# A change to a kernel

A Trainium2 kernel in raw Bass for eight cores. Each change is traced through the code before it is run; then its result is given, and at the end why.

## The inputs

From the reference program:

~~~python
kernel_name = 'mk_flamingo_gated_d4_seqx_r8_5a6b1c'
~~~

The reference program's inputs, by name, type and shape, before any split over the cores:

~~~text
x: float32 [8, 56, 256]
ctx_2048: float32 [8, 1500, 256]
mask_BxS2_ik0: int32 [8, 1500]
mask_BxS2_bf1: bool [8, 1500]
g_xattn: float32 [4]
g_ffn: float32 [4]
L0_xattn_Wq: float32 [256, 256]
L0_xattn_bq: float32 [256]
L0_xattn_Wk: float32 [256, 256]
L0_xattn_bk: float32 [256]
L0_xattn_Wv: float32 [256, 256]
L0_xattn_bv: float32 [256]
L0_xattn_Wo: float32 [256, 256]
L0_xattn_bo: float32 [256]
L0_xattn_ln_gamma: float32 [256]
L0_xattn_ln_beta: float32 [256]
L0_xattn_residual_scale: float32 []
L0_ffn_w_gate_router: float32 [8, 256]
L0_ffn_w_gate_proj: float32 [8, 96, 256]
L0_ffn_w_up_proj: float32 [8, 96, 256]
L0_ffn_w_down_proj: float32 [8, 256, 96]
L1_xattn_Wq: float32 [256, 256]
L1_xattn_Wk: float32 [256, 64]
L1_xattn_Wv: float32 [256, 64]
L1_xattn_Wo: float32 [256, 256]
L1_ffn_gate_w: float32 [32, 256]
L1_ffn_Wg: float32 [32, 96, 256]
L1_ffn_Wu: float32 [32, 96, 256]
L1_ffn_Wd: float32 [32, 256, 96]
L2_xattn_Wq: float32 [256, 256]
L2_xattn_Wg: float32 [256, 256]
L2_xattn_bg: float32 [256]
L2_xattn_Wkv: float32 [512, 256]
L2_xattn_Wo: float32 [256, 256]
L2_ffn_W_router: float32 [256, 8]
L2_ffn_We_gate: float32 [8, 256, 176]
L2_ffn_We_up: float32 [8, 256, 176]
L2_ffn_We_down: float32 [8, 176, 256]
L2_ffn_Ws_gate: float32 [256, 352]
L2_ffn_Ws_up: float32 [256, 352]
L2_ffn_Ws_down: float32 [352, 256]
L3_xattn_Wq: float32 [256, 256]
L3_xattn_bq: float32 [256]
L3_xattn_Wkv: float32 [256, 512]
L3_xattn_bkv: float32 [512]
L3_xattn_Wp: float32 [256, 256]
L3_xattn_bp: float32 [256]
L3_ffn_wa: float32 [256, 16]
L3_ffn_rg: float32 [16, 256, 128]
L3_ffn_rgb: float32 [16, 128]
L3_ffn_rw1: float32 [16, 256, 128]
L3_ffn_rb1: float32 [16, 128]
L3_ffn_rw2: float32 [16, 128, 256]
L3_ffn_rb2: float32 [16, 256]
L3_ffn_sg: float32 [2, 256, 128]
L3_ffn_sgb: float32 [2, 128]
L3_ffn_sw1: float32 [2, 256, 128]
L3_ffn_sb1: float32 [2, 128]
L3_ffn_sw2: float32 [2, 128, 256]
L3_ffn_sb2: float32 [2, 256]
~~~

## The kernel

This version passes the check below. Parts that the changes do not touch are left out, as marked.

~~~python
import math
import numpy as np
import concourse.bass as bass
from concourse import mybir
from contextlib import ExitStack
FP32 = mybir.dt.float32
BF16 = mybir.dt.bfloat16
U32 = mybir.dt.uint32
I32 = mybir.dt.int32
U8 = mybir.dt.uint8
U16 = mybir.dt.uint16
ALU = mybir.AluOpType
ACT = mybir.ActivationFunctionType
X_AXIS = mybir.AxisListType.X
XY_AXES = mybir.AxisListType.XY
N_CORES = 8
B, S, D = 8, 56, 256
TP = 64
P2 = 2 * TP
T = 1500
KP, KN = 125, 12
KC = 500
H, HD = 16, 16
KT = D // 128
EPS_LN = 1e-5
ROUND = 12582912.0
BANK = 512
def wait(engine, semaphore, value):
    if value > 0:
        engine.wait_ge(semaphore, value)
# ... lines 31 to 35 left out
    def sb(self, name, shape, dt=FP32):
        return (self.region or self.kept).enter_context(self.nc.sbuf_tensor(name, shape, dt))
    def sem(self, name):
        return self.kept.enter_context(self.nc.semaphore(name))
    def link(self, instruction):
        self.dve_steps += 1
        instruction.then_inc(self.dve_step, 1)
        self.nc.vector.wait_ge(self.dve_step, self.dve_steps)
# ... lines 44 to 49 left out
        self.P, self.name, self.stack = P, name, ExitStack()
    def sb(self, name, shape, dt=FP32):
        return self.stack.enter_context(self.P.nc.sbuf_tensor(f"{self.name}_{name}", shape, dt))
# ... lines 53 to 56 left out
        self.P = P
        P.x, P.xn = P.sb("x", [P2, D]), P.sb("xn", [P2, D])
        P.xnT = P.sb("xnT", [128, KT, P2])
        P.norm_stats, P.norm_mean_var = P.sb("norm_stats", [P2, 6]), P.sb("norm_mean_var", [P2, 2])
        P.norm_var_eps, P.norm_sd, P.norm_rstd = P.sb("norm_var_eps", [P2, 1]), P.sb("norm_sd", [P2, 1]), P.sb("norm_rstd", [P2, 1])
        P.ident, P.pair_sum = P.sb("ident", [128, 128]), P.sb("pair_sum", [128, 128])
        P.ident16 = P.sb("ident16", [128, 128], BF16)
        P.consts = P.sb("consts", [128, 4 + 32 + 2 + 1])
        P.head_mask, P.iota, P.half_mask, P.row3 = P.consts[:, 0:4], P.consts[:, 4:36], P.consts[:, 36:38], P.consts[:, 38:39]
        P.table_trials = P.sb("table_trials", [1, 32])
        self.raw = P.sb("raw_gates", [128, 9])
        P.gates = P.sb("gates", [128, 9])
        P.x_loaded, P.consts_loaded = P.sem("x_loaded"), P.sem("consts_loaded")
        P.ident16_ready, P.gates_done = P.sem("ident16_ready"), P.sem("gates_done")
        P.ctx_loaded = P.sem("ctx_loaded")
        P.x_done, P.dve_step = P.sem("x_done"), P.sem("dve_step")
        P.norm_var, P.norm_std, P.norm_xn = P.sem("norm_var"), P.sem("norm_std"), P.sem("norm_xn")
        P.norm_turned, P.xnT_ready = P.sem("norm_turned"), P.sem("xnT_ready")
    def sync(self, sp):
        P = self.P
# ... lines 77 to 83 left out
        P = self.P
# ... lines 85 to 87 left out
        P, nc = self.P, self.P.nc
# ... lines 89 to 97 left out
        self.P, self.n = P, stage + 1
        self.turned = [P.ps[:, 7 - c, 0:P2] for c in range(KT)]
    def vector(self, dve):
        P, nc, n = self.P, self.P.nc, self.n
# ... lines 102 to 114 left out
        P, nc, n = self.P, self.P.nc, self.n
# ... lines 116 to 120 left out
        P, nc, n = self.P, self.P.nc, self.n
# ... lines 122 to 124 left out
        P, nc, n = self.P, self.P.nc, self.n
# ... lines 126 to 135 left out
        self.P, self.early_pairs = P, early_pairs
        P.weights = self
        self.early = [self.slot(r) for r in range(self.SHARED)]
        self.late = list(self.early)
        P.w_loaded = [P.sem(f"w_loaded{r}") for r in range(self.EARLY_RING)]
        P.up_done, P.down_done = P.sem("up_done"), P.sem("down_done")
    def slot(self, r):
        sb = self.P.sb
# ... lines 144 to 148 left out
        self.keys, self.x3 = keys, x3
# ... lines 150 to 162 left out
        P = self.P
# ... lines 164 to 178 left out
class Ffn:
    UP_BANKS, LEAD = (0, 1, 7, 5), 2
    UP_RING = len(UP_BANKS)
    def __init__(self, P, k, first, E, n, F, routing, per, biased=False):
        self.P, self.k, self.first, self.E, self.n, self.F = P, k, first, E, n, F
# ... lines 184 to 186 left out
        sb = lambda name, shape, dt=FP32: P.sb(f"f{k}_{name}", shape, dt)
# ... lines 188 to 208 left out
        self.turn_ps = [P.ps[0:F, 2 + b, 0:P2] for b in range(2)]
# ... lines 210 to 212 left out
        P, k = self.P, self.k
# ... lines 214 to 218 left out
        P, nc, F, k = self.P, self.P.nc, self.F, self.k
# ... lines 220 to 268 left out
        P, nc, F, k = self.P, self.P.nc, self.F, self.k
# ... lines 270 to 295 left out
        P, nc, E, k, link = self.P, self.P.nc, self.E, self.k, self.P.link
# ... lines 297 to 313 left out
    def route(self, dve):
        P, nc, E, k, link = self.P, self.P.nc, self.E, self.k, self.P.link
# ... lines 316 to 363 left out
        by_copy = self.w_blk[:].rearrange("p (i t) -> p i t", t=2)
# ... lines 365 to 370 left out
class Xattn0:
    HH, HQ, VW, NB, RING = 8, 4, 32, 4, 3
    def __init__(self, P):
        self.P = P
        self.norm = Norm(P, 0)
        sb, sem = lambda name, *a: P.sb("x0_" + name, *a), lambda name: P.sem("x0_" + name)
# ... lines 377 to 385 left out
        self.score_done, self.clip_done, self.exp_done, self.pv_done = sem("score_done"), sem("clip_done"), sem("exp_done"), sem("pv_done")
        self.num_done, self.den_done, self.taken, self.o_done = sem("num_done"), sem("den_done"), sem("taken"), sem("o_done")
        self.var_ready, self.std_ready = sem("var_ready"), sem("std_ready")
        self.score_ps = [P.ps[:, 3 + 2 * p:5 + 2 * p, :] for p in range(2)]
        self.out_ps = P.ps[:, 7, :]
    N_LOADS = 11
    def allocate(self):
        P = self.P
# ... lines 394 to 399 left out
        self.num, self.den, self.rden, self.unit = (s.sb(n, [128, self.NB * S]) for n in ("num", "den", "rden", "unit"))
        self.oT = s.sb("oT", [128, self.NB, TP])
# ... lines 402 to 416 left out
        last = u - self.RING
# ... lines 418 to 421 left out
    def tensor(self, pe, next_layer):
        P, nc = self.P, self.P.nc
# ... lines 424 to 451 left out
        def weigh(n):
            pe.wait_ge(self.exp_done, n + 1)
            for head in range(H):
                g, k = head % self.NB, head // self.NB
                h, r, a = head // self.HH, head // self.HQ % 2, head % self.HQ
                last = nc.tensor.matmul(self.out_ps[self.VW * g:self.VW * (g + 1), k * S:(k + 1) * S], self.v[:, n, head, :],
                                        self.probs[n % 2][:, r, h * self.HQ + a, :], start=(n == 0), stop=(n == KN - 1),
                                        skip_group_check=True)
# ... lines 460 to 481 left out
        P, nc = self.P, self.P.nc
# ... lines 483 to 488 left out
        P, nc = self.P, self.P.nc
# ... lines 490 to 499 left out
        P, nc = self.P, self.P.nc
# ... lines 501 to 524 left out
    def vector(self, dve, keys, next_layer):
        P, nc, link = self.P, self.P.nc, self.P.link
# ... lines 527 to 541 left out
        for n in range(KN):
            dve.wait_ge(self.score_done, n + 1)
            wait(dve, self.exp_done, n - 1)
            nc.vector.tensor_scalar(self.clipped[n % 2][:].rearrange("p h a q -> p h (a q)"), self.score_ps[n % 2][0:KP, :, 0:self.HH * S], -200.0, 200.0,
                                    ALU.max, ALU.min).then_inc(self.clip_done, 1)
        dve.wait_ge(self.pv_done, KN)
        nc.vector.tensor_copy(self.num[:], self.out_ps[:, 0:self.NB * S]).then_inc(self.num_done, 1)
# ... lines 549 to 555 left out
        nc.vector.tensor_tensor(self.oT[:, :, 0:S], self.num[:].rearrange("p (k q) -> p k q", q=S),
                                self.unit[:].rearrange("p (k q) -> p k q", q=S), ALU.mult).then_inc(self.taken, 1)
# ... lines 558 to 563 left out
        nc.vector.tensor_scalar(self.var_eps[:], self.mean_var[:, 1:2], EPS_LN, None, ALU.add).then_inc(self.var_ready, 1)
# ... lines 565 to 569 left out
        nc.vector.scalar_tensor_tensor(P.x[:], delta[:], P.gates[:, 0:1], P.x[:], ALU.mult, ALU.add).then_inc(P.x_done, 1)
class Xattn1:
    G, HG, GD, VW, MASKED, HIDDEN = 4, 4, 64, 32, -2.0 ** 100, -80.0
    PAIRS = 8
# ... lines 574 to 576 left out
    def __init__(self, P):
        self.P = P
        self.norm = Norm(P, 2)
        sb, sem = lambda name, *a: P.sb("x1_" + name, *a), lambda name: P.sem("x1_" + name)
# ... lines 581 to 589 left out
        self.first_done, self.max_done, self.pick_cleared, self.pick_ready = sem("first_done"), sem("max_done"), sem("pick_cleared"), sem("pick_ready")
        self.shift_done, self.shifted = sem("shift_done"), sem("shifted")
        self.score_done, self.exp_done, self.pv_done = sem("score_done"), sem("exp_done"), sem("pv_done")
        self.num_done, self.den_done, self.out_taken, self.o_done = sem("num_done"), sem("den_done"), sem("out_taken"), sem("o_done")
        self.shift_ps, self.out_ps, self.den_ps = P.ps[:, 6, 0:2 * P2], P.ps[:, 7, 0:self.WQ], P.ps[:, 7, 256:256 + self.WQ]
# ... lines 595 to 597 left out
        P = self.P
        s = Scratch(P, "x1")
        self.qx, self.qx_shifted = s.sb("qx", [128, self.HG * TP]), s.sb("qx_shifted", [128, self.HG * TP])
        self.largest, self.pick = s.sb("largest", [P2, 2, self.THIRDS, self.G]), s.sb("pick", [P2, 2, 128])
        self.probs = [s.sb(f"probs{p}", [KP, self.G, self.WQ]) for p in range(2)]
        self.num, self.rden = s.sb("num", [128, self.WQ]), s.sb("rden", [128, self.WQ])
        self.oT = s.sb("oT", [128, self.HG, TP])
# ... lines 605 to 613 left out
    def project(self, pe, c3):
        P, nc = self.P, self.P.nc
# ... lines 616 to 618 left out
        keys = slice(c3 * KC, (c3 + 1) * KC)
        for c in range(KT):
            nc.tensor.matmul(P.ps[:, 1 + c3, 0:KC], self.wk[:, c, :], P.ctxT[:, c, keys], start=(c == 0), stop=False)
        nc.tensor.matmul(P.ps[:, 1 + c3, 0:KC], self.k_pick[:], self.k_rows[:, keys], start=False, stop=True).then_inc(self.proj_done, 1)
    def take_projection(self, act, c3):
        P, nc = self.P, self.P.nc
        act.wait_ge(self.proj_done, c3 + 1)
        nc.scalar.activation(self.kx[:, c3 * KC:(c3 + 1) * KC], P.ps[:, 1 + c3, 0:KC], ACT.Copy).then_inc(self.proj_taken, 1)
    def vector_mask(self, dve):
        nc, link = self.P.nc, self.P.link
# ... lines 629 to 631 left out
        nc.vector.tensor_scalar(self.ebias[:], self.escale[:], -1.0, -self.HIDDEN, ALU.add, ALU.mult).then_inc(self.mask_ready, 1)
# ... lines 633 to 637 left out
    def gpsimd_pick(self, pool):
        nc = self.P.nc
        pool.wait_ge(self.P.x_done, 2)
        nc.gpsimd.memset(self.pick[:], 0.0).then_inc(self.pick_cleared, 1)
# ... lines 642 to 648 left out
    def tensor(self, pe):
        P, nc = self.P, self.P.nc
# ... lines 651 to 657 left out
        for u in range(2 * self.THIRDS * self.G):
            g, c3, t = u % self.G, u // self.G % self.THIRDS, u // self.G // self.THIRDS
            rows = slice(g * 32, (g + 1) * 32)
            if u % 2 == 0:
                wait(pe, self.max_done, u // 2 - 3)
            nc.tensor.matmul(self.bank(u), self.qx[rows, t * P2:(t + 1) * P2], self.kx[rows, c3 * KC:(c3 + 1) * KC], start=True, stop=True).then_inc(self.first_done, 1)
        pe.wait_ge(self.pick_ready, 1)
# ... lines 665 to 669 left out
        def scores(u):
            n, half = divmod(u, 2)
            wait(pe, self.exp_done, u - 2)
# ... lines 673 to 677 left out
            last.then_inc(self.score_done, 1)
        def weigh(n):
            pe.wait_ge(self.exp_done, 2 * n + 2)
# ... lines 681 to 683 left out
            last.then_inc(self.pv_done, 1)
# ... lines 685 to 694 left out
        nc.tensor.matmul(self.den_ps, self.den_pick[:], self.num[:], start=True, stop=True, skip_group_check=True).then_inc(self.den_done, 1)
        pe.wait_ge(self.out_taken, 1)
# ... lines 697 to 700 left out
    def scalar(self, act):
        P, nc = self.P, self.P.nc
        self.norm.scalar(act, ACT.Exp)
        act.wait_ge(self.mask_ready, 1)
        for u in range(2 * KN):
            n, half = divmod(u, 2)
            act.wait_ge(self.score_done, u + 1)
            wait(act, self.pv_done, n - 1)
            nc.scalar.activation(self.probs[n % 2][:, 2 * half:2 * half + 2, :], P.ps[0:KP, 2 * (u % 3):2 * (u % 3) + 2, 0:self.WQ], ACT.Exp,
                                 bias=self.ebias[:, n:n + 1], scale=self.escale[:, n:n + 1]).then_inc(self.exp_done, 1)
    def vector(self, dve):
        P, nc, link = self.P, self.P.nc, self.P.link
# ... lines 713 to 716 left out
        nc.vector.scalar_tensor_tensor(self.qx[:], P.ps[:, 5, 0:self.HG * TP], 0.25, self.q_rows[:], ALU.mult, ALU.add).then_inc(self.q_taken, 1)
        dve.wait_ge(self.pick_cleared, 2)
        for v in range(self.THIRDS * self.G):
            g, c3, t = 2 * v % self.G, 2 * v // self.G % self.THIRDS, 2 * v // self.G // self.THIRDS
            dve.wait_ge(self.first_done, 2 * v + 2)
            nc.vector.tensor_reduce(self.largest[:, t, c3, g:g + 2], P.ps[:, 2 * (v % 4):2 * (v % 4) + 2, 0:KC], X_AXIS, ALU.max).then_inc(self.max_done, 1)
        dve.wait_ge(self.max_done, self.THIRDS * self.G)
        nc.vector.tensor_reduce(self.picked(HD + 3), self.largest[:].rearrange("p t c g -> p t g c"), X_AXIS, ALU.max, negate=True).then_inc(self.pick_ready, 1)
        dve.wait_ge(self.q_taken, 1)
        dve.wait_ge(self.shift_done, 1)
        nc.vector.tensor_tensor(self.qx_shifted[:], self.qx[:], self.shift_ps, ALU.add).then_inc(self.shifted, 1)
        dve.wait_ge(self.pv_done, KN)
        nc.vector.tensor_copy(self.num[:], self.out_ps).then_inc(self.num_done, 1)
        dve.wait_ge(self.den_done, 1)
        link(nc.vector.reciprocal(self.rden[:], self.den_ps))
        nc.vector.tensor_tensor(self.oT[:, :, 0:S], self.num[:].rearrange("p (a q) -> p a q", q=S), self.rden[:].rearrange("p (a q) -> p a q", q=S),
                                ALU.mult).then_inc(self.out_taken, 1)
        dve.wait_ge(self.o_done, 1)
        nc.vector.scalar_tensor_tensor(P.x[:], P.ps[:, 0, 0:D], P.gates[:, 1:2], P.x[:], ALU.mult, ALU.add).then_inc(P.x_done, 1)
class Xattn2:
    RING = 3
    N_LOADS = 6
    def __init__(self, P):
        self.P = P
        self.norm = Norm(P, 4)
        sb, sem = lambda name, *a: P.sb("x2_" + name, *a), lambda name: P.sem("x2_" + name)
# ... lines 743 to 746 left out
        self.kv_done, self.low_done, self.relu_done, self.exp_done = (sem(n) for n in ("kv_done", "low_done", "relu_done", "exp_done"))
# ... lines 748 to 752 left out
        self.out_ps = P.ps[:, 5, 0:4 * TP].rearrange("p (h w t) -> p h w t", h=2, w=2)
    def allocate(self):
        P = self.P
        s = Scratch(P, "x2")
        self.fq, self.lq, self.eq, self.gateT, self.oT = (s.sb(n, [128, 2, TP]) for n in ("fq", "lq", "eq", "gateT", "oT"))
# ... lines 758 to 760 left out
        self.rden = s.sb("rden", [128, 2, TP])
# ... lines 762 to 768 left out
    def tensor(self, pe):
        P, nc = self.P, self.P.nc
        pe.wait_ge(P.x_done, 5)
        pe.wait_ge(self.loaded, 16 * self.N_LOADS)
        def project(n):
            wait(pe, self.v_done, n - 1)
            wait(pe, self.low_done, n - 1)
# ... lines 776 to 810 left out
    def scalar(self, act):
        P, nc = self.P, self.P.nc
# ... lines 813 to 815 left out
        nc.scalar.activation(self.eq[:], self.lq[:], ACT.Exp).then_inc(self.q_exp, 1)
        for n in range(KN):
            r = n % self.RING
            act.wait_ge(self.kv_done, n + 1)
            wait(act, self.fk_done, n - 2)
            nc.scalar.activation(self.pos[r][:], self.k_ps[n % 2], ACT.Relu).then_inc(self.relu_done, 1)
            act.wait_ge(self.low_done, n + 1)
            nc.scalar.activation(self.ek[r][:], self.low[r][:], ACT.Exp).then_inc(self.exp_done, 1)
# ... lines 824 to 828 left out
    def vector(self, dve):
        P, nc, link = self.P, self.P.nc, self.P.link
# ... lines 831 to 837 left out
        nc.vector.tensor_tensor(self.fq[:], self.fq[:], self.eq[:], ALU.add).then_inc(self.fq_ready, 1)
        def features(n):
            r = n % self.RING
            dve.wait_ge(self.relu_done, n + 1)
            dve.wait_ge(self.exp_done, n + 1)
            wait(dve, self.sum_done, n - 2)
            nc.vector.tensor_tensor(self.fk[r][:], self.pos[r][:], self.ek[r][:], ALU.add).then_inc(self.fk_done, 1)
        for n in range(KN):
            r = n % self.RING
            dve.wait_ge(self.kv_done, n + 1)
            wait(dve, self.sum_done, n - 2)
            nc.vector.tensor_copy(self.vx[r][:, :, 0:128], self.v_ps[n % 2].rearrange("p (h d) -> p h d", h=2)).then_inc(self.v_done, 1)
            wait(dve, self.exp_done, n - 2)
# ... lines 851 to 866 left out
        nc.vector.tensor_tensor(self.oT[:], self.rden[:], self.gateT[:], ALU.mult).then_inc(self.out_read, 1)
        dve.wait_ge(self.o_done, 1)
        nc.vector.scalar_tensor_tensor(P.x[:], P.ps[:, 0, 0:D], P.gates[:, 2:3], P.x[:], ALU.mult, ALU.add).then_inc(P.x_done, 1)
class Queries3:
    PAIRS = H // 2
    ROWS = 3 * 2 * HD
    N_LOADS = 3
    def __init__(self, P):
        self.P = P
        self.norm = Norm(P, 6)
        sb, sem = lambda name, *a: P.sb("q3_" + name, *a), lambda name: P.sem("q3_" + name)
        self.wq, self.bq, self.pair_mask = sb("wq", [128, KT, D]), sb("bq", [128, D]), sb("pair_mask", [self.ROWS, P2])
        self.loaded = sem("loaded")
        self.q_done, self.parts_done, self.turned, self.qS_ready = sem("q_done"), sem("parts_done"), sem("turned"), sem("qS_ready")
        self.q_ps, self.turn_ps = P.ps[:, 3, 0:D], P.ps[0:self.ROWS, 5, :].bitcast(BF16)
    def allocate(self):
        P = self.P
        sb = lambda name, *a: P.sb("q3_" + name, *a)
# ... lines 885 to 894 left out
        P, nc = self.P, self.P.nc
# ... lines 896 to 900 left out
    def turn(self, pe):
        P, nc = self.P, self.P.nc
        pe.wait_ge(self.parts_done, 1)
        pe.wait_ge(P.ident16_ready, 1)
        turned = self.turn_ps.rearrange("p (n t) -> p n t", t=TP)
# ... lines 906 to 908 left out
        last.then_inc(self.turned, 1)
    def scalar(self, act):
        self.norm.scalar(act, ACT.Exp)
    def vector(self, dve):
        P, nc, link = self.P, self.P.nc, self.P.link
# ... lines 914 to 930 left out
        dve.wait_ge(self.turned, 1)
        nc.vector.tensor_tensor(self.qS[:], self.turn_ps.rearrange("p (n t) -> p n t", t=P2),
                                self.pair_mask[:].unsqueeze(1).broadcast_to([self.ROWS, self.PAIRS, P2]), ALU.mult).then_inc(self.qS_ready, 1)
class Keys3:
    TILES = 6
    SLABS = B * KN // TILES
# ... lines 937 to 941 left out
    def __init__(self, P, queries):
# ... lines 943 to 954 left out
        self.part1_done, self.part2_done, self.stored = sem("part1_done"), sem("part2_done"), [sem(f"stored{x}") for x in range(3)]
# ... lines 956 to 979 left out
    def sync(self, sp, first_keys):
        def load(s):
            r = s % self.CTX_RING
            wait(sp, self.kv_done, self.TILES * (s - self.CTX_RING + 1))
# ... lines 984 to 1001 left out
    def tensor(self, pe):
        P, nc = self.P, self.P.nc
        def turn(s):
            pe.wait_ge(self.khat_done, s + 1)
            for h in range(2):
                wait(pe, self.part0_done, 2 * (s - 1) + h + 1)
                wait(pe, self.rest_done, 2 * (s - 1) + h + 1)
# ... lines 1009 to 1015 left out
        for s in range(self.SLABS):
            pe.wait_ge(self.ctx_in[s % self.CTX_RING], 16 * (s // self.CTX_RING + 1))
            for j in range(self.TILES):
                t = s * self.TILES + j
                wait(pe, self.kv_taken, t - self.RING + 1)
                bank = self.kv_ps[t % self.RING]
                for c in range(KT):
                    nc.tensor.matmul(bank, self.ctx[s % self.CTX_RING][:, c, j * KP:(j + 1) * KP], self.wkv[:, c, :], start=(c == 0), stop=False,
                                     skip_group_check=True)
                nc.tensor.matmul(bank[:, D:2 * D], self.one_rows[:], self.b_rows[:], start=False, stop=True, skip_group_check=True).then_inc(self.kv_done, 1)
# ... lines 1026 to 1039 left out
    def scalar(self, act):
        P, nc = self.P, self.P.nc
        def first_part(s, h):
            act.wait_ge(self.turn_done, 2 * s + h + 1)
            wait(act, self.stored[0], 16 * s)
            nc.scalar.activation(self.part[0][:, h], self.turn_ps[h], ACT.Copy).then_inc(self.part0_done, 1)
        def second_part(s, h):
            act.wait_ge(self.rest_done, 2 * s + h + 1)
            wait(act, self.stored[1], 16 * s)
            nc.scalar.activation(self.part[1][:, h], self.rest[h][:], ACT.Copy).then_inc(self.part1_done, 1)
        for s in range(self.SLABS):
            for j in range(self.TILES):
                t = s * self.TILES + j
                act.wait_ge(self.kv_done, t + 1)
                if j == 0:
                    wait(act, self.steps_done, s - 1)
# ... lines 1056 to 1070 left out
    def gpsimd(self, pool):
        P, nc = self.P, self.P.nc
        def last_part(s):
            for h in range(2):
                pool.wait_ge(self.part1_done, 2 * s + h + 1)
                wait(pool, self.stored[2], 16 * s)
                nc.gpsimd.tensor_tensor(self.part[2][:, h], self.rest[h][:], self.part[1][:, h], ALU.subtract).then_inc(self.part2_done, 1)
        for s in range(self.SLABS):
            pool.wait_ge(self.steps_done, s + 1)
            steps = self.heads(self.steps[s % 2][:])
            nc.gpsimd.tensor_tensor(steps, steps, self.wide(self.scale[s % 2]), ALU.mult).then_inc(self.khat_done, 1)
# ... lines 1082 to 1085 left out
    def vector_bias(self, dve):
# ... lines 1087 to 1091 left out
        for x in range(3):
            link(nc.vector.tensor_copy(part, rest))
            if x == 0:
                link(nc.vector.tensor_scalar(rows, part, P.ident[:, x:x + 1], None, ALU.mult))
            else:
                link(nc.vector.scalar_tensor_tensor(rows, part, P.ident[:, x:x + 1], rows, ALU.mult, ALU.add))
# ... lines 1098 to 1100 left out
    def vector(self, dve):
# ... lines 1102 to 1104 left out
        def rest(s):
            for h in range(2):
                dve.wait_ge(self.part0_done, 2 * s + h + 1)
                wait(dve, self.part2_done, 2 * (s - 1) + h + 1)
                nc.vector.tensor_tensor(self.rest[h][:], self.turn_ps[h], self.part[0][:, h], ALU.subtract).then_inc(self.rest_done, 1)
        for s in range(self.SLABS):
            r = s % 2
            dve.wait_ge(self.kv_taken, self.TILES * (s + 1))
            k, steps = self.k[r], self.steps[r]
            wait(dve, self.khat_done, s - 1)
            link(nc.vector.tensor_tensor(k[:], k[:], self.bkv[0:KP, 0:D].unsqueeze(1).broadcast_to([KP, self.TILES, D]), ALU.add))
            link(nc.vector.tensor_reduce(self.scale[r][:], self.heads(k[:]), X_AXIS, ALU.max, apply_absolute_value=True))
            link(nc.vector.tensor_scalar(self.scale[r][:], self.scale[r][:], 1.0 / 127.0, 1e-8, ALU.mult, ALU.max))
            link(nc.vector.reciprocal(self.inv[r][:], self.scale[r][:]))
            wait(dve, self.turn_done, 2 * (s - 1))
            link(nc.vector.tensor_tensor(self.heads(steps[:]), self.heads(k[:]), self.wide(self.inv[r]), ALU.mult))
            nc.vector.tensor_scalar(steps[:], steps[:], ROUND, -ROUND, ALU.add, ALU.add).then_inc(self.steps_done, 1)
            if s + 1 >= self.LAG:
                rest(s + 1 - self.LAG)
            link(nc.vector.tensor_reduce(self.row[:], self.v32[:, s * self.TILES:(s + 1) * self.TILES, :].rearrange("p n d -> p d n"), X_AXIS, ALU.max,
                                         apply_absolute_value=True))
            link(nc.vector.tensor_tensor(self.vmax[:], self.vmax[:], self.row[:], ALU.max))
        nc.vector.tensor_copy(self.row[:, 0:1], self.vmax[:, 0:1]).then_inc(self.vmax_turned, 1)
        for s in range(self.SLABS + 1 - self.LAG, self.SLABS):
            rest(s)
        dve.wait_ge(self.vmax_turned, 2)
        link(nc.vector.tensor_reduce(self.v_scale[:], self.vscale_ps[:, 0:2 * KP].rearrange("p (h t) -> p h t", h=2), X_AXIS, ALU.max))
        link(nc.vector.tensor_scalar(self.v_scale[:], self.v_scale[:], 1.0 / 127.0, 1e-8, ALU.mult, ALU.max))
        link(nc.vector.reciprocal(self.vinv[:], self.v_scale[:]))
        for h in range(2):
            last = nc.vector.tensor_scalar(self.vdiag[:, h, :], P.ident[:], self.vinv[:, h:h + 1], None, ALU.mult)
        last.then_inc(self.diag_done, 1)
        dve.wait_ge(self.row_done, 1)
        nc.vector.tensor_copy(self.row[:], self.vscale_ps[0:KP, 256:256 + D]).then_inc(self.row_ready, 1)
class Xattn3:
# ... lines 1140 to 1148 stand in the diff
    ROWS = 3 * 2 * HD
    def __init__(self, P, queries, keys):
        self.P, self.queries, self.keys = P, queries, keys
# ... lines 1152 to 1168 stand in the diff
    def allocate(self):
        P, keys = self.P, self.keys
        s = Scratch(P, "x3")
        width = self.SLOT * self.CHUNK
        keys_ring = s.sb("kS", [128, self.K_SLOTS * width], BF16)
        self.kS = [keys_ring[0:self.ROWS, r * width:(r + 1) * width] for r in range(self.K_SLOTS)]
        last_first = (self.PAIRS - 1) * self.NC // self.SLOT % self.K_SLOTS
        free = self.K_SLOTS - self.NC // self.SLOT
# ... lines 1177 to 1185 stand in the diff
        self.delta = P.acc
        s.free()
    def early_loads(self, sp):
        dram = self.P.dram
        sp.dma_start(self.wp[:], dram["x3_wp"].rearrange("(c p) n -> p c n", p=128)).then_inc(self.loaded, 16)
        sp.dma_start(self.bp[:], dram["x3_bp"]).then_inc(self.loaded, 16)
    N_LOADS = 2
    def first_bank(self, g, k):
        return self.P.ps[:, 2 * (g % 2 if g < self.NC else 0) + k, 0:KC]
    def sync(self, sp):
        for x in range(3):
            sp.wait_ge(self.keys.stored[x], 16 * self.keys.SLABS)
        sp.wait_ge(self.keys.row_ready, 1)
        for u in range(self.FIRST_SLOTS, self.PAIRS * self.NC // self.SLOT):
            wait(sp, self.score_done, self.SLOT * (u - self.K_SLOTS + 1))
            self.load(sp, u)
    def load(self, sp, u):
        r = u % self.K_SLOTS
        p, c = divmod(u * self.SLOT, self.NC)
        for x in range(3):
            sp.dma_start(self.kS[r][x * 2 * HD:(x + 1) * 2 * HD, :],
                         self.keys.kT_dram[x, p * 2 * HD:(p + 1) * 2 * HD, c * self.CHUNK:(c + self.SLOT) * self.CHUNK]).then_inc(self.k_loaded[r], 16)
    def sync_first(self, sp):
        sp.wait_ge(self.keys.kv_done, B * KN)
        sp.wait_ge(self.keys.steps_done, self.keys.SLABS)
        needed = -(-self.FIRST_SLOTS * self.SLOT * self.CHUNK // self.keys.ROWS)
        for x in range(3):
            sp.wait_ge(self.keys.stored[x], 16 * needed)
        for u in range(self.FIRST_SLOTS):
            self.load(sp, u)
    def tensor(self, pe):
# ... lines 1217 to 1219 left out
        pe.wait_ge(self.keys.row_ready, 1)
        def scores(bank, g, k):
            slot, at = self.kS[g // self.SLOT % self.K_SLOTS], g % self.SLOT * self.CHUNK + k * KC
            return nc.tensor.matmul(bank, self.queries.qS[:, g // self.NC, :], slot[:, at:at + KC], start=True, stop=True)
        def first(g, k):
            u = g // self.SLOT
            if g % self.SLOT == 0 and k == 0:
                pe.wait_ge(self.k_loaded[u % self.K_SLOTS], 48 * (u // self.K_SLOTS + 1))
            wait(pe, self.max_done, 2 * g + k - (3 if g <= self.NC else 1))
            scores(self.first_bank(g, k), g, k).then_inc(self.first_done, 1)
        def second(g):
            wait(pe, self.exp_done, g - 1)
            if g == 0:
                pe.wait_ge(self.max_done, 2 * self.NC)
            for k in range(2):
                last = scores(self.score_ps[g % 2][:, k, :], g, k)
# ... lines 1236 to 1255 stand in the diff
                first(g, k)
            if g >= self.AHEAD - 2:
                second(g - self.AHEAD + 2)
        for g in range(chunks):
            turn(g)
            if g + self.AHEAD < chunks:
                first(g + self.AHEAD, 0)
            if g + 2 < chunks:
                second(g + 2)
            if g >= 1:
# ... lines 1266 to 1282 stand in the diff
            for t in range(2):
                last = nc.tensor.matmul(P.ps[t * TP:(t + 1) * TP, 2, 0:D], self.oT[:, h, :], self.wp[:, h, :], start=(h == 0), stop=(h == 1))
        last.then_inc(self.o_done, 1)
    def scalar(self, act):
        P, nc = self.P, self.P.nc
        def exponential(g):
            p, c = divmod(g, self.NC)
            if c == 0:
# ... lines 1291 to 1316 stand in the diff
            p, c = divmod(g, self.NC)
            for k in range(2):
                dve.wait_ge(self.first_done, 2 * g + k + 1)
                nc.vector.tensor_reduce(self.largest[:, p % 2, 2 * c + k:2 * c + k + 1], self.first_bank(g, k), X_AXIS, ALU.max).then_inc(self.max_done, 1)
            if c == self.NC - 1:
                dve.wait_ge(self.max_done, 2 * g + 2)
                link(nc.vector.tensor_reduce(self.m[:], self.largest[:, p % 2, :], X_AXIS, ALU.max, negate=True))
                link(nc.vector.tensor_tensor(self.m[:], self.m[:], self.queries.pair_scale[:, p:p + 1], ALU.mult))
                wait(dve, self.exp_done, self.NC * (p - 1))
                nc.vector.tensor_scalar(self.bias[:, p % 2:p % 2 + 1], self.m[:], math.log(255.0), None, ALU.add).then_inc(self.bias_ready, 1)
        def copied(g):
# ... lines 1328 to 1335 stand in the diff
        chunks = self.PAIRS * self.NC
        dve.wait_ge(self.keys.row_ready, 1)
        for g in range(self.AHEAD):
# ... lines 1339 to 1347 stand in the diff
                first(g + self.AHEAD)
        link(nc.vector.tensor_reduce(self.den[:], self.sums[:], X_AXIS, ALU.add))
# ... lines 1350 to 1372 stand in the diff
def build_program(nc, dram, out):
    P = Program(nc, dram, out)
    with P.kept:
        P.ps = P.kept.enter_context(nc.psum_tensor("banks", [128, 8, BANK], FP32))
        setup = Setup(P)
        f0 = Ffn(P, 0, 0, 8, 8, 96, "softmax_of_top", 1)
        f1 = Ffn(P, 1, 4, 32, 32, 96, "top8", 1)
        f2 = Ffn(P, 2, 20, 8, 20, 88, "softmax", 2)
        f3 = Ffn(P, 3, 30, 16, 18, 128, "sigmoid", 1, biased=True)
        weights = Weights(P, f3.first)
        queries = Queries3(P)
        keys = Keys3(P, queries)
        x3 = Xattn3(P, queries, keys)
        with ExitStack() as P.region:
# ... lines 1387 to 1393 left out
        with ExitStack() as P.region:
            keys.allocate_values()
            queries.allocate()
            x3.allocate_maxima()
            keys.allocate()
            x3.allocate()
            weights.allocate_late(keys, x3)
        P.region = None
        stored = P.sem("stored")
        with nc.Block() as block:
            @block.sync
            def _(sp):
# ... lines 1406 to 1408 left out
                keys.early_loads(sp)
# ... lines 1410 to 1413 left out
                keys.sync(sp, x3.sync_first)
# ... lines 1415 to 1417 left out
                sp.dma_start(out, P.x[0:S, :]).then_inc(stored, 16)
# ... lines 1419 to 1565 left out
~~~

## The check

Each version is built for the chip and then run in the instruction-level simulator with its race detector on. The run must end, and the outputs must be finite and agree with the reference within bounds. A version can fail by a data race, a semaphore race, a deadlock, NaN or inf, wrong values, a read of memory that it has not written, or a refusal by the build. The simulator fills memory that was never written with NaN and refuses most reads of bytes that still belong to an earlier tile.

## Change 1, to the kernel above

~~~diff
--- before.py
+++ after.py
@@ -1140,9 +1140,10 @@
     PAIRS = H // 2
     CHUNK = 1000
     NC = B * T // CHUNK
-    TILES = CHUNK // KP
+    TILES, SPARE = CHUNK // KP, 128 - KP
     AHEAD = NC + 2
-    V_AHEAD = 3
+    GROUPS, HALF = 4, PAIRS // 2
+    V_AHEAD, BY_SCALAR, BY_VECTOR = 3, 3, 4
     K_SLOTS, SLOT = 9, 2
     FIRST_SLOTS = 4
     EARLY_FREE = PAIRS * NC - NC + SLOT
@@ -1152,17 +1153,19 @@
         sb, sem = lambda name, *a: P.sb("x3_" + name, *a), lambda name: P.sem("x3_" + name)
         self.wp, self.bp = sb("wp", [128, KT, D]), sb("bp", [128, D])
         self.loaded = sem("loaded")
-        self.v_scaled, self.v8_done = sem("v_scaled"), sem("v8_done")
+        self.v_scaled, self.v8_done, self.v8_by_pool = sem("v_scaled"), sem("v8_done"), sem("v8_by_pool")
         self.k_loaded = [sem(f"k_loaded{r}") for r in range(self.K_SLOTS)]
         self.first_done, self.max_done, self.bias_ready = sem("first_done"), sem("max_done"), sem("bias_ready")
-        self.score_done, self.exp_done = sem("score_done"), sem("exp_done")
+        self.score_done, self.exp_done, self.spare_clear = sem("score_done"), sem("exp_done"), sem("spare_clear")
+        self.pick_ready, self.sums_taken, self.added = sem("pick_ready"), sem("sums_taken"), sem("added")
         self.turn_done, self.copied, self.pv_done = sem("turn_done"), sem("copied"), sem("pv_done")
         self.out_taken, self.out_turned, self.o_ready, self.o_turned, self.oT_ready, self.o_done = (
             sem(n) for n in ("out_taken", "out_turned", "o_ready", "o_turned", "oT_ready", "o_done"))
         self.score_ps = [P.ps[:, 2 + 2 * r:4 + 2 * r, 0:KC] for r in range(2)]
-        self.turn_ps = P.ps[0:KP, 6, :].bitcast(BF16).rearrange("p (n t) -> p n t", t=P2)
+        self.turn_ps = P.ps[:, 6, :].bitcast(BF16).rearrange("p (n t) -> p n t", t=P2)
         self.turned_steps = P.ps[0:KP, 6, :].bitcast(U16).rearrange("p (n a t) -> p n a t", a=2, t=TP)
-        self.out_ps = P.ps[:, 7, 0:4 * 2 * S].rearrange("p (b t) -> p b t", b=4)
+        self.sums_ps = P.ps[:, 7, 0:self.HALF * 2 * S].rearrange("p (b t) -> p b t", b=self.HALF)
+        self.out_ps = P.ps[:, 0, 0:2 * 2 * S].rearrange("p (h t) -> p h t", h=2)
     def allocate_maxima(self):
         sb = lambda name, *a: self.P.sb("x3_" + name, *a)
         self.largest, self.bias, self.m = sb("largest", [P2, 2, 2 * self.NC]), sb("bias", [P2, 2]), sb("m", [P2, 1])
@@ -1177,9 +1180,10 @@
         self.early_free = keys_ring[:, (last_first - free) * width:(last_first + 1) * width].bitcast(FP32)
         self.v8 = keys.values[0:KP].bitcast(BF16).rearrange("p (n h x d) -> p n h x d", h=self.PAIRS, x=2, d=2 * HD)[:, :, :, 0, :]
         self.v_steps = [s.sb(f"v_steps{r}", [KP, self.TILES, 2 * HD]) for r in range(2)]
-        self.steps = [s.sb(f"steps{r}", [P2, self.CHUNK], U16) for r in range(2)]
+        self.steps = [s.sb(f"steps{r}", [P2, self.CHUNK + self.SPARE], U16) for r in range(2)]
         self.r8T = [s.sb(f"r8T{r}", [KP, self.TILES, 2, S], BF16) for r in range(2)]
-        self.out, self.o = s.sb("out", [P2, 4, 128]), s.sb("o", [P2, 2, D])
+        self.out, self.o = s.sb("out", [P2, 2, 128]), s.sb("o", [P2, 2, 128])
+        self.sums_by_group, self.pick = s.sb("sums_by_group", [P2, 2, self.HALF, 2 * S]), s.sb("pick", [P2, 2 * HD])
         self.sums, self.den = s.sb("sums", [P2, self.PAIRS, self.NC]), s.sb("den", [P2, self.PAIRS])
         self.rden = s.sb("rden", [P2, self.PAIRS, 2])
         self.o_half, self.oT = s.sb("o_half", [128, 2, TP]), s.sb("oT", [128, 2, TP])
@@ -1236,20 +1240,30 @@
             last.then_inc(self.score_done, 1)
         def turn(g):
             pe.wait_ge(self.exp_done, g + 1)
+            pe.wait_ge(self.spare_clear, 2)
             wait(pe, self.copied, g)
             bits = self.steps[g % 2][:].bitcast(BF16)
             for i in range(self.TILES):
-                last = nc.tensor.transpose(self.turn_ps[:, i, :], bits[:, i * KP:(i + 1) * KP], P.ident16[:])
+                last = nc.tensor.transpose(self.turn_ps[:, i, :], bits[:, i * KP:i * KP + 128], P.ident16[:])
             last.then_inc(self.turn_done, 1)
         def weigh(g):
             p, c = divmod(g, self.NC)
-            pe.wait_ge(self.v8_done, g + 1)
+            self.wait_rounded(pe, g)
             pe.wait_ge(self.copied, g + 1)
+            if g == self.HALF * self.NC:
+                pe.wait_ge(self.sums_taken, 1)
             for i in range(self.TILES):
-                row = (p % 2 * 2 + i % 2) * 2 * HD
-                last = nc.tensor.matmul(self.out_ps[row:row + 2 * HD, p // 2], self.v8[:, c * self.TILES + i, p, :], self.r8T[g % 2][:, i].rearrange("p a t -> p (a t)"),
-                                        start=(c == 0 and i < 2), stop=(c == self.NC - 1 and i >= self.TILES - 2), skip_group_check=True)
+                row = i % self.GROUPS * 2 * HD
+                last = nc.tensor.matmul(self.sums_ps[row:row + 2 * HD, p % self.HALF], self.v8[:, c * self.TILES + i, p, :], self.r8T[g % 2][:, i].rearrange("p a t -> p (a t)"),
+                                        start=(c == 0 and i < self.GROUPS), stop=(c == self.NC - 1 and i >= self.TILES - self.GROUPS), skip_group_check=True)
             last.then_inc(self.pv_done, 1)
+        def add_groups(h):
+            pe.wait_ge(self.sums_taken, h + 1)
+            pe.wait_ge(self.pick_ready, 1)
+            for b in range(self.HALF):
+                last = nc.tensor.matmul(self.out_ps[b * 2 * HD:(b + 1) * 2 * HD, h], self.pick[:], self.sums_by_group[:, h, b], start=(h == 0), stop=True,
+                                        skip_group_check=True)
+            last.then_inc(self.added, 1)
         chunks = self.PAIRS * self.NC
         for g in range(self.AHEAD):
             for k in range(2):
@@ -1266,17 +1280,20 @@
                 weigh(g - 1)
             if g + self.AHEAD < chunks:
                 first(g + self.AHEAD, 1)
+            if g == chunks - self.NC // 2:
+                pe.wait_ge(self.max_done, 2 * chunks)
+                add_groups(0)
         weigh(chunks - 1)
+        add_groups(1)
         pe.wait_ge(self.out_taken, 1)
-        turned = P.ps[:, 0, 0:4 * 128].rearrange("p (b d) -> p b d", b=4)
-        for b in range(4):
-            last = nc.tensor.transpose(turned[:, b, :], self.out[:, b, :], P.ident[:])
+        turned = P.ps[:, 3, 0:2 * 128].rearrange("p (h d) -> p h d", h=2)
+        for h in range(2):
+            last = nc.tensor.transpose(turned[:, h, :], self.out[:, h, :], P.ident[:])
         last.then_inc(self.out_turned, 1)
         pe.wait_ge(self.o_ready, 1)
         back = P.ps[:, 1, 0:2 * 128].rearrange("p (h t) -> p h t", h=2)
         for h in range(2):
-            for j in range(2):
-                last = nc.tensor.matmul(back[:, h, :], self.o[:, j, h * 128:(h + 1) * 128], P.ident[:], start=(j == 0), stop=(j == 1))
+            last = nc.tensor.transpose(back[:, h, :], self.o[:, h, :], P.ident[:])
         last.then_inc(self.o_turned, 1)
         pe.wait_ge(self.oT_ready, 1)
         for h in range(2):
@@ -1291,26 +1308,35 @@
                 act.wait_ge(self.bias_ready, p + 1)
             act.wait_ge(self.score_done, g + 1)
             wait(act, self.turn_done, g - 1)
-            nc.scalar.activation(self.steps[g % 2][:].rearrange("p (k n) -> p k n", k=2), self.score_ps[g % 2], ACT.Exp, bias=self.bias[:, p % 2:p % 2 + 1],
+            nc.scalar.activation(self.steps[g % 2][:, 0:self.CHUNK].rearrange("p (k n) -> p k n", k=2), self.score_ps[g % 2], ACT.Exp, bias=self.bias[:, p % 2:p % 2 + 1],
                                  scale=self.queries.pair_scale[:, p:p + 1], accum_out=self.sums[:, p, c:c + 1]).then_inc(self.exp_done, 1)
         chunks = self.PAIRS * self.NC
         exponential(0)
         for g in range(chunks):
             if g + 1 < chunks:
                 exponential(g + 1)
-            if g % 2 == 0:
+            if g % self.BY_SCALAR == 0:
                 act.wait_ge(self.turn_done, g + 1)
                 wait(act, self.pv_done, g - 1)
                 nc.scalar.activation(self.r8T[g % 2][:], self.turned_steps[:, :, :, 0:S], ACT.Copy).then_inc(self.copied, 1)
+    def wait_rounded(self, engine, g):
+        by_vector = g // self.BY_VECTOR + 1
+        engine.wait_ge(self.v8_done, by_vector)
+        wait(engine, self.v8_by_pool, g + 1 - by_vector)
     def gpsimd(self, pool):
         P, nc = self.P, self.P.nc
         pool.wait_ge(self.keys.row_ready, 1)
         for g in range(self.PAIRS * self.NC):
             p, c = divmod(g, self.NC)
-            wait(pool, self.v8_done, g - 1)
+            if g >= 2:
+                self.wait_rounded(pool, g - 2)
             nc.gpsimd.tensor_tensor(self.v_steps[g % 2][:], self.keys.v32[:, c * self.TILES:(c + 1) * self.TILES, p * 2 * HD:(p + 1) * 2 * HD],
                                     self.keys.row[:, p * 2 * HD:(p + 1) * 2 * HD].unsqueeze(1).broadcast_to([KP, self.TILES, 2 * HD]), ALU.mult)\
                 .then_inc(self.v_scaled, 1)
+            if g % self.BY_VECTOR != 0:
+                pool.wait_ge(self.v_scaled, g + 1)
+                nc.gpsimd.tensor_scalar(self.v8[:, c * self.TILES:(c + 1) * self.TILES, p, :], self.v_steps[g % 2][:], ROUND, -ROUND, ALU.add, ALU.add)\
+                    .then_inc(self.v8_by_pool, 1)
     def vector(self, dve):
         P, nc, link = self.P, self.P.nc, self.P.link
         def first(g):
@@ -1328,8 +1354,13 @@
             dve.wait_ge(self.turn_done, g + 1)
             wait(dve, self.pv_done, g - 1)
             nc.vector.tensor_copy(self.r8T[g % 2][:], self.turned_steps[:, :, :, 0:S]).then_inc(self.copied, 1)
+        def taken(h):
+            dve.wait_ge(self.pv_done, (h + 1) * self.HALF * self.NC)
+            nc.vector.tensor_copy(self.sums_by_group[:, h], self.sums_ps).then_inc(self.sums_taken, 1)
         def rounded_values(g):
             p, c = divmod(g, self.NC)
+            if g % self.BY_VECTOR != 0:
+                return
             dve.wait_ge(self.v_scaled, g + 1)
             nc.vector.tensor_scalar(self.v8[:, c * self.TILES:(c + 1) * self.TILES, p, :], self.v_steps[g % 2][:], ROUND, -ROUND, ALU.add, ALU.add)\
                 .then_inc(self.v8_done, 1)
@@ -1339,9 +1370,15 @@
             first(g)
             if self.AHEAD - 2 - self.V_AHEAD <= g < self.AHEAD - 2:
                 rounded_values(g - self.AHEAD + 2 + self.V_AHEAD)
+        dve.wait_ge(self.keys.part2_done, 2 * self.keys.SLABS)
+        nc.vector.tensor_reduce(self.pick[:], P.ident[:].rearrange("p (j d) -> p d j", d=2 * HD), X_AXIS, ALU.add).then_inc(self.pick_ready, 1)
+        for r in range(2):
+            nc.vector.memset(self.steps[r][:, self.CHUNK:], 0).then_inc(self.spare_clear, 1)
         for g in range(chunks):
-            if g % 2 == 1:
+            if g % self.BY_SCALAR != 0:
                 copied(g)
+            if g == self.HALF * self.NC:
+                taken(0)
             if g + self.V_AHEAD < chunks:
                 rounded_values(g + self.V_AHEAD)
             if g + self.AHEAD < chunks:
@@ -1350,23 +1387,20 @@
         link(nc.vector.reciprocal(self.den[:], self.den[:]))
         for t in range(2):
             link(nc.vector.tensor_scalar(self.rden[:, :, t], self.den[:], P.half_mask[:, t:t + 1], None, ALU.mult))
-        dve.wait_ge(self.pv_done, chunks)
-        by_copy = self.out[:].rearrange("p b (a t) -> p b a t", a=2)
+        by_copy = self.out[:].rearrange("p h (a t) -> p h a t", a=2)
         nc.vector.memset(by_copy[:, :, :, S:], 0.0)
-        nc.vector.tensor_copy(by_copy[:, :, :, 0:S], self.out_ps.rearrange("p b (a t) -> p b a t", a=2)).then_inc(self.out_taken, 1)
+        taken(1)
+        dve.wait_ge(self.added, 2)
+        for h in range(2):
+            last = nc.vector.tensor_scalar(by_copy[:, h, :, 0:S], self.out_ps[:, h].rearrange("p (a t) -> p a t", a=2), self.keys.v_scale[:, h:h + 1], None, ALU.mult)
+        last.then_inc(self.out_taken, 1)
         dve.wait_ge(self.out_turned, 1)
-        turned = P.ps[:, 0, 0:4 * 128].rearrange("p (n j t e) -> p n j t e", j=2, t=2, e=HD)
-        for j in range(2):
-            last = nc.vector.tensor_tensor(self.o[:, j].rearrange("p (n t e) -> p n t e", t=2, e=HD), turned[:, :, j],
-                                           self.rden[:].unsqueeze(3).broadcast_to([P2, self.PAIRS, 2, HD]), ALU.mult)
-        last.then_inc(self.o_ready, 1)
+        nc.vector.tensor_tensor(self.o[:].rearrange("p h (n e) -> p (h n) e", e=HD), P.ps[:, 3, 0:2 * 128].rearrange("p (n e) -> p n e", e=HD),
+                                self.rden[:].rearrange("p n t -> p (n t)").unsqueeze(2).broadcast_to([P2, H, HD]), ALU.mult).then_inc(self.o_ready, 1)
         dve.wait_ge(self.o_turned, 1)
         back = P.ps[:, 1, 0:2 * 128].rearrange("p (h t) -> p h t", h=2)
-        for h in range(2):
-            link(nc.vector.tensor_scalar(self.o_half[:, h], back[:, h, 0:TP], self.keys.v_scale[:, h:h + 1], None, ALU.mult))
-        for h in range(2):
-            last = nc.vector.scalar_tensor_tensor(self.oT[:, h], back[:, h, TP:], self.keys.v_scale[:, h:h + 1], self.o_half[:, h], ALU.mult, ALU.add)
-        last.then_inc(self.oT_ready, 1)
+        link(nc.vector.tensor_copy(self.o_half[:], back[:, :, 0:TP]))
+        nc.vector.tensor_tensor(self.oT[:], self.o_half[:], back[:, :, TP:], ALU.add).then_inc(self.oT_ready, 1)
         dve.wait_ge(self.o_done, 1)
         link(nc.vector.tensor_tensor(self.delta[:], P.ps[:, 2, 0:D], self.bp[:], ALU.add))
         nc.vector.scalar_tensor_tensor(P.x[:], self.delta[:], P.gates[:, 3:4], P.x[:], ALU.mult, ALU.add).then_inc(P.x_done, 1)
~~~

### Trace

1. Hunks in order.
 - Constants: PAIRS=8, NC=12, 96 chunks, TILES=8, SPARE=3, AHEAD=14, GROUPS=4, HALF=4, BY_SCALAR=3, BY_VECTOR=4.
 - Semaphores `v8_by_pool`, `spare_clear`, `pick_ready`, `sums_taken`, `added`. Views: `turn_ps` takes 128 partitions of bank 6, `sums_ps` [128,4,112] is in bank 7, `out_ps` [128,2,112] in bank 0.
 - Allocation: `steps` 1003 wide, `out` and `o` [128,2,128], new `sums_by_group` and `pick`.
 - PE: 128-column transposes, `weigh` over four row groups, `add_groups`, tail in banks 3 and 1.
 - ACT: exp into columns 0:1000, copies at g%3==0.
 - Pool: rounds values at g%4!=0.
 - DVE: `pick`, spare memsets, copies at g%3!=0, `taken`, a new tail.

2. Transposes. Tile i reads `bits[:, i*KP:i*KP + 128]`; i=0 reads 0..127, i=3 reads 375..502, i=7 reads 875..1002, the last column of 1003. Who writes 1000..1002? The DVE memsets of both slots, each raising `spare_clear`, and `turn` waits for 2. The exp writes only 0:1000, so it never touches them again. Output [128,128] of bf16, eight times, is 2048 bytes, one bank. The unit-step, even-length output suits the 2-byte transpose rule of the Trainium skill's PSUM page. Partitions 125..127 receive neighbouring tile data, and `turned_steps` reads only 0:KP. Closed.

3. Do the memsets and `pick` land on old keys bytes still in use? DVE first passes first(13). Chunks 8..13 use slots 4..6, loaded in `sync` after `stored[x]` reaches 16*SLABS for all x. Thus `first_done` carries the stores, and `part2_done` at 32 (two per slab, 16 slabs) is also waited for. `pick` reduces ident as [128,32,4] over j, giving 1 where row%32==d. PE reaches second(1) in its prologue without `spare_clear`, so no cycle forms.

4. `copied` has two incrementing engines. ACT does 0,3,...,93; DVE does 1,2,4,...,95. Can copy 2 count before copy 1? Copy g waits `turn_done` g+1, and turn(g) waits `copied` g. The increments form one chain. Slot reuse: copy g waits `pv_done` g-1, which covers weigh(g-2). Copy 95 stays on DVE (95%3=2), so its wait for turn 96 still orders exp 95 before the `den` reduction.

5. Rounding. `wait_rounded`: g=0 needs vector 1, pool 0; g=3 needs 1 and 3; g=4 needs 2 and 3; g=95 needs 24 and 72. These are exactly the counts of multiples of four and the others up to g. Each semaphore has one incrementing engine. Pool at g=2 waits v8_done 1 before overwriting v_steps[0]; at g=3 it waits pool count 1 for v_steps[1]. Its own rounding waits `v_scaled` g+1, so the Pool read after write has a semaphore. All operands are SBUF, fp32 in and bf16 out. DVE rounds 0 in its prologue, 4 in iteration 1, 96 never. Pool at g=6 waits for the second, which DVE reaches. Closed.

6. `weigh`. Rows (i%4)*32, column p%4. The starts are i<4 at c=0, one per quadrant; i=4..7 accumulate. At p=1 the start clears quadrant bits of bank 7, but the p=0 columns are complete and their data stays. Chunk 48 would overwrite column 0: PE waits `sums_taken` 1. DVE's taken(0) in iteration 48 waits `pv_done` 48, raised by weigh(47) in PE iteration 48. Does PE need something DVE issues later? In iteration 48, first(62,0) needs `max_done` 123 and first(62,1) needs 124; DVE iteration 47 gives 124. turn(48) needs 48 copies, the last from DVE iteration 47. ACT's exp(48) is issued in iteration 47. weigh(48) comes in PE iteration 49 and follows taken(0). turn(49) needs ACT copy 48, independent of DVE. No cycle.

7. `add_groups(0)` runs at PE g=90 after `max_done` 192. The last first(95) was issued in iteration 81, so this is reachable, and banks 0 and 1 have no readers left. h=0 starts per quadrant b, clearing the entire bank-0 quadrant, and writes columns 0..111. h=1 uses start=False on columns 112..223: are their bits clear? The h=0 start cleared them, no PE write to bank 0 falls between, and the first h=1 matmul in that quadrant overwrites. Shapes: pick [128,32] against [128,112] into [32,112]. Each quadrant gets one h=1 matmul. Correct.

8. Second half: taken(1) waits `pv_done` 96, PE waits `sums_taken` 2, then DVE waits `added` 2. `pick_ready` was raised early. The removed `pv_done` wait stood before the memset of `out`; that memset now touches only `out` columns S:, with no earlier x3 user, and `pv_done` 96 is waited for inside taken(1). FIFO order on DVE lets `last` raise `out_taken`.

9. Scale and layout. Partition b*32+d of half h is feature h*128+b*32+d, the index of `v_scale[:, h:h+1]`, which the old tail used on the same feature rows. Transposed in bank 3, rows are (a,t) and columns the 128 features. Bank 3's last score user is chunk 94, whose exp PE has awaited through turn(95). `rden` flattened gives 16 heads, e=16, and the half mask selects the matching head. Pads S: are zero. `back` in bank 1 is read one PSUM operand at a time, and `o_half` is linked before the sum. The final projection in bank 2 waits `oT_ready`.

10. Space: `sums_by_group` adds 3584 bytes, `pick` 128, `steps` 12; `out` and `o` give back 2048, net 1676 bytes before padding. The total and the late-weight aliases depend on left-out lines.

11. Forecast: no fault follows from the printed lines. The riskiest new access is the h=1 matmul with start=False into bank 0, closed by `start=(h == 0)` in the same quadrant after `pe.wait_ge(self.max_done, 2 * chunks)`. Remaining doubt is the unseen space total. The version is expected to pass.

Verdict before the run: it passes the check (chance of passing: 85 in 100).

### Result

The version passed the check. It also gave the right result on a Trainium2 chip.

## Why change 1 passed

A near version failed with a data race:

~~~text
RaceCondition: Single-core race (core 0)
READ(x3_v_steps0) without proper synchronization with prior op WRITE(x3_v_steps0) which is Pool instruction #69, but this READ is only synchronized with Pool instructions through #62.
Prior Instruction I-8559 :  PL TensorTensor wait:S[x3_v8_done]>=3 out=[dt.float32@x3_v_steps0_set:[[256, 125], [1, 256]]] in=[dt.float32@values_set+8192:[[24576, 125], [256, 8], [1, 32]], dt.float32@k3_row_set:[[256, 125], [0, 8], [1, 32]]] op=AluOpType.mult  update:S[x3_v_scaled]++1
[cut]
~~~

From that version to this one:

~~~diff
--- before.py
+++ after.py
@@ -1154,5 +1154,5 @@
         self.wp, self.bp = sb("wp", [128, KT, D]), sb("bp", [128, D])
         self.loaded = sem("loaded")
-        self.v_scaled, self.v8_done = sem("v_scaled"), sem("v8_done")
+        self.v_scaled, self.v8_done, self.v8_by_pool = sem("v_scaled"), sem("v8_done"), sem("v8_by_pool")
         self.k_loaded = [sem(f"k_loaded{r}") for r in range(self.K_SLOTS)]
         self.first_done, self.max_done, self.bias_ready = sem("first_done"), sem("max_done"), sem("bias_ready")
@@ -1249,5 +1249,5 @@
         def weigh(g):
             p, c = divmod(g, self.NC)
-            pe.wait_ge(self.v8_done, g + 1)
+            self.wait_rounded(pe, g)
             pe.wait_ge(self.copied, g + 1)
             if g == self.HALF * self.NC:
@@ -1320,4 +1320,8 @@
                 wait(act, self.pv_done, g - 1)
                 nc.scalar.activation(self.r8T[g % 2][:], self.turned_steps[:, :, :, 0:S], ACT.Copy).then_inc(self.copied, 1)
+    def wait_rounded(self, engine, g):
+        by_vector = g // self.BY_VECTOR + 1
+        engine.wait_ge(self.v8_done, by_vector)
+        wait(engine, self.v8_by_pool, g + 1 - by_vector)
     def gpsimd(self, pool):
         P, nc = self.P, self.P.nc
@@ -1325,5 +1329,6 @@
         for g in range(self.PAIRS * self.NC):
             p, c = divmod(g, self.NC)
-            wait(pool, self.v8_done, g - 1)
+            if g >= 2:
+                self.wait_rounded(pool, g - 2)
             nc.gpsimd.tensor_tensor(self.v_steps[g % 2][:], self.keys.v32[:, c * self.TILES:(c + 1) * self.TILES, p * 2 * HD:(p + 1) * 2 * HD],
                                     self.keys.row[:, p * 2 * HD:(p + 1) * 2 * HD].unsqueeze(1).broadcast_to([KP, self.TILES, 2 * HD]), ALU.mult)\
@@ -1332,5 +1337,5 @@
                 pool.wait_ge(self.v_scaled, g + 1)
                 nc.gpsimd.tensor_scalar(self.v8[:, c * self.TILES:(c + 1) * self.TILES, p, :], self.v_steps[g % 2][:], ROUND, -ROUND, ALU.add, ALU.add)\
-                    .then_inc(self.v8_done, 1)
+                    .then_inc(self.v8_by_pool, 1)
     def vector(self, dve):
         P, nc, link = self.P, self.P.nc, self.P.link
~~~

The easiest place to break was the sharing of value rounding between two engines. DVE rounds chunks with g % 4 == 0 and Pool rounds the others. Pool rewrites both `v_steps` slots; DVE reads only slot 0 and Pool reads both.

`wait_rounded` keeps it right. `by_vector = g // self.BY_VECTOR + 1` is waited for on `v8_done`, and the remainder on `v8_by_pool`. Before g=2 rewrites slot 0, Pool therefore needs DVE's own count of 1.

In the near version both engines raised `v8_done`. Pool's roundings of 1, 2 and 3 alone give 3, which meets `S[x3_v8_done]>=3` at g=4. The named write is that multiplication: offset 8192 is c=4 in elements, into `x3_v_steps0`.

The message is cut before the reader, but the printed code leaves only DVE's rounding of chunk 0, which waits for `v_scaled` 1. Pool's own rounding of chunk 2 stands before the g=4 write in Pool's order, and DVE's rounding of chunk 4 waits for that write. Counting Pool's compute instructions back from #69 (TS3, TT3, TS2, TT2, TS1, TT1, TT0) puts chunk 0's multiplication at #62, the stated limit.

The rule comes from the code and the message: a total over two unordered incrementers that one engine alone can reach does not say which engine has finished. `copied` also has two incrementers, but there `turn(g)` waits for g copies and copy g waits for `turn(g)`, so its increments form a chain.

The trace in hindsight. The forecast was right. Step 5 decided it: it recounted `wait_rounded` and noted that "Each semaphore has one incrementing engine", which is exactly what the near version lacked. Recounted, g=95 needs 24 from DVE and 72 from Pool, as the step says. No conclusion of a step is false, but one sentence of step 2 is too broad: for tile 7, partitions 125..127 receive the zeroed spare columns and not neighbouring tile data. Nothing depends on it, since only 0:KP is read. Step 11 ranked the h=1 matmul into bank 0 as the riskiest access. That access is closed by the h=0 starts, but the near run places the sharper risk in step 5's counters. Step 10 left the space total and the late-weight aliases open because their lines are left out. The pass settles both for this build, and the chip run gave the right result.

To carry over. When work on a shared ring of buffers is split between two engines, check whether each wait's count can be reached by one engine alone while the other still has to read the slot. Keep a shared counter where other waits put its increments in one chain.
